# A change to a kernel

A Trainium2 kernel in raw Bass. Each change is traced through the code before it is run; then its result is given, and at the end why.

## The inputs

From the reference program:

~~~python
kernel_name = 'mk_vit_tower_d1_tok_img4096_r4_6351e1'
~~~

The reference program's inputs, by name, type and shape:

~~~text
x: float32 [32, 128, 64, 2]
L0_tok_log_dt: float32 [128]
L0_tok_B: float32 [128, 64, 2]
L0_tok_inv_A_real: float32 [128, 64]
L0_tok_A_imag: float32 [128, 64]
L0_attn_weight: float32 [1024, 1024]
L0_attn_bias: float32 [1024]
L0_ffn_W: float32 [1024, 1024]
L0_ffn_b: float32 [1024]
L0_ffn_A: float32 [4, 8, 1024]
L0_ffn_Bm: float32 [4, 1024, 8]
L0_ffn_Wr: float32 [4, 1024]
~~~

## The kernel

This version passes the check below. Parts that the changes do not touch are left out, as marked.

~~~python
from contextlib import ExitStack
from math import factorial, log, pi
import concourse.bass as bass
from concourse import mybir
F32 = mybir.dt.float32
F32R = mybir.dt.float32r
F16 = mybir.dt.float16
BF16 = mybir.dt.bfloat16
U32 = mybir.dt.uint32
U16 = mybir.dt.uint16
ALU = mybir.AluOpType
ACT = mybir.ActivationFunctionType
# ... lines 13 to 15 left out
L = 1024
# ... lines 17 to 19 left out
KB = L // P
HT = 8
TT = HT * C
TILES = H // HT
SUB = TT // P
HS = P // C
KL = 3 * ER + 2
HALF = L // 2
# ... lines 28 to 57 left out
FIRST = 2
ACT_FROM = 6
A11, A12, S1, S2, S4, S3, A22 = range(7)
FORMS = 7
EACH = 8
LOWERED = 6
T1, T3, T2, T4 = range(4)
# ... lines 65 to 68 left out
def program(nc, x, log_dt, B, inv_A_real, A_imag, attn_w, attn_b, ffn_w, ffn_b, lora_a, lora_b,
            gate_w, out):
    with ExitStack() as ctx:
# ... lines 72 to 114 left out
        residual = sb("residual", [P, 2, SUB, L])
# ... lines 116 to 119 left out
        forms = sb("forms", [P, FORMS, HALF])
        junk = sb("junk", [P, L], BF16)
        stat_1 = sb("stat_1", [P, 8])
        stat_2 = sb("stat_2", [P, 8])
# ... lines 124 to 140 left out
        m_mean, m_eps, m_bias, m_eps_sum = (m_scale[:, k:k + 1] for k in range(4, 8))
# ... lines 142 to 153 left out
        def by_token(buffer, part):
            return buffer.bitcast(F16).rearrange("p (s l) -> p s l", s=2)[:, part, :]
        def x1_part(part, home):
            return home.bitcast(F16).rearrange("p (s k t) -> p s k t", s=2, k=KB)[:, part, :, :]
        def x1_home(t, i):
            homes = {(0, 1): x2[:, 1, :], (FIRST + 1, 0): residual[:, 1, 0, :]}
            return homes[t, i] if isinstance(t, int) and (t, i) in homes else x1[:, :]
        def x2_part(i, part):
            return x2[:, i, :].bitcast(F16).rearrange("p (s k t) -> p s k t", s=2, k=KB)[:, part, :, :]
        def form_part(f, part):
            return forms[:, f, :].bitcast(F16).rearrange("p (s k t) -> p s k t", s=2, k=KB // 2)[:, part, :, :]
        def form_rows(f):
            return {A11: xn[:, 0:HALF], A12: xn[:, HALF:L], A22: xn_b[:, HALF:L], S1: form_sum[:, :],
                    S2: xn_b[:, 0:HALF], S4: xn[:, HALF:L], S3: form_sum[:, :]}[f]
        def form_slot(f):
            return {A11: 0, A12: 1, A22: 2, S1: 3, S2: 0, S4: 1, S3: 3}[f]
        def again_rows(j):
            return last_again if j == 3 else again
        def again_half(j, a, column):
            if j == 3:
                return last_again[a][:, 2 * column:2 * column + 2, :]
            return again[a][:, column * HALF:(column + 1) * HALF]
        def sum_rows(j, f):
            return {T1: again_half(j, 0, 0), T3: again_half(j, 1, 0), T2: again_half(j, 1, 1), T4: again_half(j, 0, 1)}[f]
# ... lines 178 to 184 stand in the diff
        ps_g1 = ctx.enter_context(nc.psum_tensor("ps_g1", [P, 2, HALF], F32))
        ps_g2 = ctx.enter_context(nc.psum_tensor("ps_g2", [P, 2, HALF], F32))
        ps_a = ctx.enter_context(nc.psum_tensor("ps_a", [P, 2, HALF], F32))
        ps_x = ctx.enter_context(nc.psum_tensor("ps_x", [P, HALF], F32))
        ps_p = ctx.enter_context(nc.psum_tensor("ps_p", [P, HALF], F32))
        def whole(ps):
            return ps[:, :, :].rearrange("p a b -> p (a b)")
        bank_a, bank_b, bank_c = ps_g2[:, 0, :], ps_g2[:, 1, :], ps_x[:, :]
# ... lines 193 to 243 left out
        s_ssq1, s_ssq2 = sem("square_sum1_ready"), sem("square_sum2_ready")
        s_log1, s_log2 = sem("log_var1_ready"), sem("log_var2_ready")
        s_y1, s_y2 = sem("rstd_guess1_ready"), sem("rstd_guess2_ready")
# ... lines 247 to 249 left out
        s_lo1, s_lo2 = sem("x1_lo_ready"), sem("x2_lo_ready")
        s_x1, s_x2 = sem("x1_transposed"), sem("x2_transposed")
        s_g1 = sem("attn_product_done")
        s_h2 = sem("h2_ready")
# ... lines 254 to 260 left out
        s_out = [sem("result_stored_0"), sem("result_stored_1")]
        s_again, s_sum = sem("ffn_weight_rows_loaded_again"), sem("weight_sums_ready")
        s_sum_hi, s_sum_lo, s_sum_t = sem("weight_sums_hi"), sem("weight_sums_lo"), sem("weight_sums_transposed")
# ... lines 264 to 266 left out
        s_form_t = [sem(f"x2_form_{f}_transposed") for f in range(FORMS)]
        s_product, s_taken = sem("ffn_partial_product_done"), sem("ffn_partial_product_taken")
# ... lines 269 to 354 left out
        def _(sp):
# ... lines 356 to 364 left out
            def turn_x(T):
                sp.wait_ge(s_xh, SUB * (T - BY_PE + 1))
                sp.wait_ge(s_xt_sb, T)
                sp.dma_start_transpose(x_halves_t.rearrange("p i q k -> p (i q) k"),
                                       x_halves.rearrange("p i q k -> p (i q k)")).then_inc(s_xht, 16)
# ... lines 370 to 386 left out
            def turn_x1(t, i):
# ... lines 388 to 390 left out
                elif isinstance(t, int) and (t, i) == (FIRST + 1, 0):
                    sp.wait_ge(s_out[0], 64 * FIRST)
# ... lines 393 to 395 left out
                sp.dma_start_transpose(x1_part(0, home), by_token(x1_tok[:, :], 0)).then_inc(s_x1, 16)
                sp.wait_ge(s_lo1, 2 * t + i + 1)
                sp.dma_start_transpose(x1_part(1, home), by_token(x1_tok[:, :], 1)).then_inc(s_x1, 16)
# ... lines 399 to 402 left out
            def turn_lora_b():
                sp.wait_ge(s_lbn, 3)
                sp.dma_start_transpose(lb[:, :, :], lbn_rows.bitcast(F16)).then_inc(s_lbt, 16)
            def turn_x2(t, i):
                if (t, i) == (0, 1):
                    sp.wait_ge(s_g1, 2)
# ... lines 409 to 413 left out
            def store_rows(t, i, p):
                for q in range(HS):
                    sp.dma_start(out_rows[HT * t + HS * i + q, :, :], residual[q * C:(q + 1) * C, p, i, :])\
                        .then_inc(s_out[i], 16)
# ... lines 418 to 420 left out
            def store_pair(t, i, p):
                sp.wait_ge(s_taken, EACH * (t - FIRST) + (5, 8)[i])
                store_rows(t, i, p)
            def load_again(j):
                if j == 3:
                    sp.wait_ge(s_g2, 2 * FIRST)
                else:
# ... lines 428 to 439 stand in the diff
                        sum_tok(j, f)).then_inc(s_sum_t, 16)
            def turn_form(t, f, lowered, used):
# ... lines 442 to 449 stand in the diff
                    forms[:, f, :].bitcast(F16).rearrange("p (a t) -> p a t", t=P),
                    form_tok[:, form_slot(f), :, :].rearrange("p s l -> p (s l)")).then_inc(s_form_t[f], 16)
            def turn_first_forms(t):
                turn_form(t, A11, 1, 1)
                turn_form(t, A12, 1, 2)
            def turn_second_forms(t):
                turn_form(t, S1, 3, 2)
                turn_form(t, A22, 2, 7)
            def turn_third_forms(t):
                turn_form(t, S2, 4, 3)
                turn_form(t, S4, 5, 5)
            def turn_pair_lora(t):
                if isinstance(t, int) and t == FIRST:
                    sp.wait_ge(s_g2, 2 * FIRST)
                else:
                    sp.wait_ge(s_product, EACH * (t - FIRST))
# ... lines 466 to 513 left out
            turn_sums(0)
# ... lines 515 to 517 left out
            turn_lora(1, 0)
            turn_x2(1, 1)
            turn_x(3)
            turn_sums(1)
            load_again(2)
            store(1, 0)
# ... lines 524 to 543 stand in the diff
                turn_first_forms(t)
                if turns:
                    turn_x1(t + 1, 0)
                if loads:
# ... lines 548 to 554 stand in the diff
            step(TILES - 1, 1, loads=False, turns=False)
            turn_third_forms(TILES - 1)
            turn_form(TILES - 1, S3, 6, 6)
            store_pair(TILES - 2, 1, 0)
            turn_pair_lora(TILES - 1)
            store_pair(TILES - 1, 0, 1)
            t, tau = TILES - 1, TILES - 1 - FIRST
            for o in range(2):
                sp.wait_ge(s_taken, EACH * tau + 7 + o)
                for q in range(HS if o == 0 else 2):
                    sp.dma_start(out_rows[HT * t + HS + q, :, o * HALF:(o + 1) * HALF],
                                 residual[q * C:(q + 1) * C, 1, 1, o * HALF:(o + 1) * HALF]).then_inc(s_out[1], 16)
            sp.wait_ge(s_out[0], 64 * TILES)
            sp.wait_ge(s_out[1], 64 * (TILES - 1) + 128)
        @block.tensor
        def _(pe):
            def turn_x(T):
                pe.wait_ge(s_x, 64 * T + 64)
                at_least(pe, s_xt_sb, T)
                for part in range(2):
                    for i in range(SUB):
                        rows = x_raw[:, i, :, :].rearrange("p d (n r) -> p r (d n)", r=2)[:, part, :]
                        mm = pe.transpose(ps_x[:, part * TT + i * P:part * TT + (i + 1) * P], rows,
                                          ident[:, :])
                mm.then_inc(s_xt, 1)
            def s4(T, i):
                whole_words = isinstance(T, int) and 2 * T + i < WHOLE
# ... lines 582 to 597 left out
            def attn_part(t, i, ks, halves=(0, 1), ps=ps_g1):
                for k in ks:
                    for part, ws in ((0, wa_hi), (0, wa_lo), (1, wa_hi)):
                        for o in halves:
                            mm = pe.matmul(ps[:, o, :], x1_part(part, x1_home(t, i))[:, k, :], ws[:, k, o * HALF:(o + 1) * HALF],
                                           start=k == 0 and part == 0 and ws is wa_hi,
                                           stop=k == KB - 1 and part == 1)
                return mm
            def attn(t, i):
                pe.wait_ge(s_x1, 32 * (2 * t + i + 1))
                at_least(pe, s_h2, 2 * t + i)
                attn_part(t, i, range(KB)).then_inc(s_g1, 1)
# ... lines 610 to 698 left out
            pe.wait_ge(s_x1, 32)
# ... lines 700 to 704 left out
            attn_part(0, 0, range(KB), (1,)).then_inc(s_g1, 1)
            turn_x(1)
            turn_lora_a()
            pe.wait_ge(s_x1, 64)
            attn_part(0, 1, range(0, 6), ps=ps_g2)
            attn_part(0, 1, range(6, KB), ps=ps_g2).then_inc(s_g1, 1)
# ... lines 711 to 716 left out
            pe.wait_ge(s_h2, 2)
# ... lines 718 to 725 left out
            def step(t, i, ahead=False):
                b = before(t, i)
                s4(*after(t, i))
                attn(t, i)
                project(*b)
                ffn_part(*b, range(KB))
                if ahead:
                    s4(t + 1, i)
                ffn_end(*b)
            def add_form(bank, f, weights, start):
                for k in range(KB // 2):
                    for part, w in ((0, 0), (0, 1), (1, 0)):
                        mm = pe.matmul(bank, form_part(f, part)[:, k, :], weights(w, k),
                                       start=start and k == 0 and part == 0 and w == 0,
                                       stop=k == KB // 2 - 1 and part == 1, skip_group_check=True)
                return mm
# ... lines 742 to 744 left out
            def plain(row, column):
                def weights(w, k):
                    return (wf_hi, wf_lo)[w][:, KB // 2 * row + k, column * HALF:(column + 1) * HALF]
                return weights
# ... lines 749 to 752 left out
            def project_pair(t):
                tau = t - FIRST
                for f in (A11, A12, S1, A22):
                    pe.wait_ge(s_form_t[f], 16 * tau + 16)
                if isinstance(t, int) and t == FIRST:
                    pe.wait_ge(s_proj_sum, 4 * FIRST)
                    pe.wait_ge(s_wg_gap, 5)
                else:
                    pe.wait_ge(s_pair_sum, 2 * tau)
                for i, first, second in ((0, A11, A12), (1, S1, A22)):
# ... lines 763 to 772 left out
            def product_1(t):
                pe.wait_ge(s_form_t[A11], 16 * (t - FIRST) + 16)
                if isinstance(t, int) and t == FIRST:
                    pe.wait_ge(s_result, 2 * FIRST)
                else:
                    pe.wait_ge(s_taken, EACH * (t - FIRST))
                add_form(bank_a, A11, plain(0, 0), True).then_inc(s_product, 1)
            def product_2(t):
                pe.wait_ge(s_form_t[A12], 16 * (t - FIRST) + 16)
                if not isinstance(t, int) or t > FIRST:
                    pe.wait_ge(s_taken, EACH * (t - FIRST) - 1)
                add_form(bank_b, A12, plain(1, 0), True)
# ... lines 785 to 809 stand in the diff
                pe.wait_ge(s_taken, EACH * (t - FIRST) + 6)
                add_lora(bank_a, 1, 1).then_inc(s_product, 1)
            def pair_step(t):
                s4(t, 1)
                last_lora(t - 2)
                attn(t, 0)
# ... lines 816 to 820 left out
                if not isinstance(t, int) or t < TILES - 1:
                    s4(t + 1, 0)
                attn(t, 1)
                second_products(t - 1)
            step(1, 0)
            step(1, 1)
            step(2, 0, ahead=True)
            attn(2, 1)
            attn(3, 0)
            s4(3, 1)
            product_1(2)
            project_pair(2)
# ... lines 833 to 841 stand in the diff
            pair_step(t)
            last_lora(t - 1)
            product_2(t)
            product_1(t)
            project_pair(t)
            product_5(t)
            product_6(t)
            second_products(t)
            last_lora(t)
        @block.scalar
        def _(act):
# ... lines 853 to 857 left out
            def split_x(T):
                act.wait_ge(s_x, 32 * T + 32 * (BY_PE + 1))
                if not isinstance(T, int):
                    act.wait_ge(s_xht, 16 * (T - BY_PE))
                for i in range(SUB):
                    words = x_raw[:, i, 0, :].bitcast(U16).rearrange("p (n q) -> p q n", q=4)
                    act.activation(x_halves[:, i, :, :].rearrange("p q (d n) -> p q d n", d=2),
                                   words.unsqueeze(2).broadcast_to((P, 4, 2, N)), ACT.Copy).then_inc(s_xh, 1)
            def join_x(T):
                act.wait_ge(s_xht, 16 * (T - BY_PE + 1))
                act.wait_ge(s_terms, 4 * T)
                words = x_t[:, :, :].bitcast(U16).rearrange("p r (i k s) -> p i r s k", i=SUB, s=2)
                for i in range(SUB):
                    a = act.activation(words[:, i, :, :, :],
                                       x_halves_t[:, i, :, :].rearrange("p (r s) k -> p r s k", s=2), ACT.Copy)
                a.then_inc(s_xt_sb, 1)
            def phases(T, i):
                at_least(act, s_frac, 2 * T + i)
                for k in range(HS):
                    a = act.activation(phase[:, k, :], steps_b[:, :], ACT.Identity,
                                       scale=z_turn[:, bass.ds(T * HT + HS * i + k, 1)], bias=quarter[:, :])
                a.then_inc(s_quarter, 1)
            def decays(T, i):
                at_least(act, s_u, 2 * T + i)
                for k in range(HS):
                    a = act.activation(decay[:, k, :], steps_b[:, :], ACT.Exp,
                                       scale=z_re[:, bass.ds(T * HT + HS * i + k, 1)])
                a.then_inc(s_decay, 1)
            def sines(T, i):
                act.wait_ge(s_frac, 2 * T + i + 1)
                act.activation(turn[:, :, :], turn[:, :, :], ACT.Sin, scale=-BELOW_TWO_PI).then_inc(s_sin, 1)
                act.preload_act_table_set("natural_log_exp_and_others")
            def high_u(T, i):
                act.wait_ge(s_u, 2 * T + i + 1)
                act.wait_ge(s_s4, 2 * T + i - 1)
                act.activation(u_split[:, i, 0, :, :], turn[:, :, :], ACT.Copy).then_inc(s_u_hi, 1)
            def high_m(T, i):
                act.wait_ge(s_m, 2 * T + i + 1)
                act.wait_ge(s_s4, 2 * T + i - 1)
                act.activation(m_split[:, i, 0, :, :], m[:, :, :], ACT.Copy).then_inc(s_m_hi, 1)
            def square_1(T, i):
                act.wait_ge(s_nm1, 2 * T + i + 1)
                act.activation(junk[:, :], whole(ps_a), ACT.Square, bias=stat_1[:, 1:2],
                               accum_out=stat_1[:, 2:3]).then_inc(s_ssq1, 1)
            def square_2(t, i, p):
                act.wait_ge(s_nm2, 2 * t + i + 1)
                act.activation(junk[:, :], residual[:, p, i, :], ACT.Square, bias=stat_2[:, 1:2],
                               accum_out=stat_2[:, 2:3]).then_inc(s_ssq2, 1)
            def rstd_guess(T, i, stat, ready, log, done, added=eps[:, :]):
                act.wait_ge(ready, 2 * T + i + 1)
                act.activation(stat[:, 3:4], stat[:, 2:3], ACT.Ln, bias=added, scale=1 / L).then_inc(log, 1)
                act.wait_ge(log, 2 * T + i + 1)
                act.activation(stat[:, 4:5], stat[:, 3:4], ACT.Exp, scale=-0.5).then_inc(done, 1)
            def high_1(T, i):
                J = 2 * T + i
                if by_act(T, i):
                    act.wait_ge(s_shift, J + 1 - ACT_FROM)
                    act.wait_ge(s_lo1, J)
                    act.activation(y[:, :], whole(ps_a), ACT.Identity, scale=stat_1[:, 7:8], bias=stat_1[:, 0:1])\
                        .then_inc(s_xn1, 1)
                act.wait_ge(s_xn1, J + 1)
                at_least(act, s_x1, 32 * (2 * T + i))
                act.activation(by_token(x1_tok[:, :], 0), y[:, :], ACT.Copy).then_inc(s_hi1, 1)
# ... lines 921 to 1007 left out
            decays(1, 0)
            ffn_hi(11, 12, 13)
            phases(1, 0)
            copy_x(1)
            ffn_hi(14)
            square_2(0, 0, 0)
            rstd_guess(0, 0, stat_2, s_ssq2, s_log2, s_y2)
# ... lines 1015 to 1019 left out
            sines(1, 0)
            phases(1, 1)
            square_2(0, 1, 0)
            rstd_guess(0, 1, stat_2, s_ssq2, s_log2, s_y2)
            gate_exp(0, 0)
            square_1(1, 0)
            rstd_guess(1, 0, stat_1, s_ssq1, s_log1, s_y1, m_eps)
            high_2(0, 1)
            decays(1, 1)
            high_1(1, 0)
            sines(1, 1)
            copy_x(2)
            decays(2, 0)
            phases(2, 0)
            def pair_exp(t):
                act.wait_ge(s_pair_soft, 7 * (t - FIRST) + 2)
# ... lines 1036 to 1047 stand in the diff
                act.wait_ge(s_xn2, 2 * t + 1)
                if isinstance(t, int) and t == FIRST:
                    act.wait_ge(s_x2, 64 * FIRST)
                else:
                    act.wait_ge(s_form_t[S2], 16 * (t - FIRST))
                    act.wait_ge(s_form_t[S4], 16 * (t - FIRST))
                act.activation(form_tok[:, 0:2, 0, :], xn[:, :].rearrange("p (a l) -> p a l", a=2), ACT.Copy)\
                    .then_inc(s_form_hi, 1)
            def high_form(t, f, ready):
                tau = t - FIRST
                if f == A22:
                    act.wait_ge(s_xn2, 2 * t + 2)
                    if isinstance(t, int) and t == FIRST:
                        act.wait_ge(s_sum_lo, 12)
                    else:
                        act.wait_ge(s_form_t[A22], 16 * tau)
                else:
                    act.wait_ge(s_form, 4 * tau + ready)
                    if f == S1:
                        at_least(act, s_form_t[S3], 16 * tau)
                    else:
                        act.wait_ge(s_form_t[{S2: A11, S4: A12, S3: S1}[f]], 16 * tau + 16)
                act.activation(form_tok[:, form_slot(f), 0, :], form_rows(f), ACT.Copy).then_inc(s_form_hi, 1)
            def step(t, i, waves):
                n = after(t, i)
                square_1(*n)
                rstd_guess(*n, stat_1, s_ssq1, s_log1, s_y1, m_eps)
                if waves:
# ... lines 1076 to 1079 left out
                square_2(t, i, t % 2)
                rstd_guess(t, i, stat_2, s_ssq2, s_log2, s_y2)
                gate_exp(*before(t, i))
                if waves:
                    high_u(t + 1, i)
                high_2(t, i)
            def waves_ahead(T, i):
                phases(T, i)
                decays(T, i)
            def first_half(t, p, waves=True, paired=True, sums=False):
                square_1(t, 1)
                rstd_guess(t, 1, stat_1, s_ssq1, s_log1, s_y1, m_eps)
                if paired:
                    high_form(t - 1, S2, 2)
                    high_form(t - 1, S4, 3)
                if waves:
                    high_m(t + 1, 0)
                high_1(t, 1)
                if waves:
                    sines(t + 1, 0)
                    phases(t + 1, 1)
                square_2(t, 0, p)
                rstd_guess(t, 0, stat_2, s_ssq2, s_log2, s_y2)
                if paired:
                    pair_exp(t - 1)
                else:
                    gate_exp(t - 1, 1)
                if waves:
# ... lines 1108 to 1117 stand in the diff
                    high_m(t + 1, 1)
                    high_1(t + 1, 0)
                    sines(t + 1, 1)
                    if x:
                        split_x(t + 2)
                square_2(t, 1, p)
                rstd_guess(t, 1, stat_2, s_ssq2, s_log2, s_y2)
                if waves:
# ... lines 1126 to 1136 stand in the diff
            step(1, 1, True)
            split_x(3)
            high_sums(1)
            waves_ahead(3, 0)
# ... lines 1141 to 1152 stand in the diff
            t = TILES - 2
            first_half(t, 0)
            decays(t + 1, 1)
            second_half(t, 0, x=False)
            t = TILES - 1
            first_half(t, 1, waves=False)
            second_half(t, 1, waves=False)
            high_form(t, S2, 2)
            high_form(t, S4, 3)
            high_form(t, S3, 4)
            pair_exp(t)
            act.wait_ge(s_taken, EACH * (t - FIRST) + 8)
            for q in range(2, HS):
                act.dma_start(out_rows[HT * t + HS + q, :, HALF:L], residual[q * C:(q + 1) * C, 1, 1, HALF:L])\
                    .then_inc(s_out[1], 16)
        @block.gpsimd
        def _(pool):
# ... lines 1170 to 1205 left out
            pool.partition_all_reduce(m_top[:, 2:4], m_top[:, 0:2], P, bass.bass_isa.ReduceOp.max)\
                .then_inc(s_m_top, 1)
            top_over_partitions(0)
            top_over_partitions(1)
            pool.iota(standard[:, :], pattern=[[1, 1]], base=0, channel_multiplier=0,
                      allow_small_or_imprecise_dtypes=True)
# ... lines 1212 to 1218 stand in the diff
                                          (T4, low_2, low_2, high_2)):
                    at_least(pool, s_sum, 4 * j + f)
                    pool.tensor_tensor(out_, less, of, ALU.subtract).then_inc(s_sum, 1)
            def add_first_form(t):
                tau = t - FIRST
                pool.wait_ge(s_xn2, 2 * t + 2)
                if not isinstance(t, int) or t > FIRST:
                    pool.wait_ge(s_form_lo, LOWERED * tau)
# ... lines 1227 to 1233 stand in the diff
                pool.wait_ge(s_form_lo, LOWERED * tau + 1)
                pool.wait_ge(s_form, 4 * tau + 2)
                pool.tensor_tensor(xn[:, HALF:L], xn[:, HALF:L], xn_b[:, 0:HALF], ALU.subtract).then_inc(s_form, 1)
                if beside:
                    pool.wait_ge(s_g1, 2 * t + 3)
                pool.wait_ge(s_form_lo, LOWERED * tau + 3)
                pool.tensor_tensor(form_sum[:, :], xn_b[:, HALF:L], xn_b[:, 0:HALF], ALU.subtract).then_inc(s_form, 1)
# ... lines 1241 to 1248 left out
            add_other_forms(TILES - 1, beside=False)
        @block.vector
        def _(dve):
# ... lines 1252 to 1258 left out
            def round_turns(T, i):
                J = 2 * T + i
                dve.wait_ge(s_quarter, J + 1)
                if isinstance(T, int):
                    at_least(dve, s_s4, min(J, WHOLE))
                dve.tensor_scalar(turn[:, :, :], phase[:, :, :], MAGIC, MAGIC, ALU.add, ALU.subtract)\
                    .then_inc(s_round, 1)
                dve.wait_ge(s_round, J + 1)
                dve.tensor_tensor(turn[:, :, :], turn[:, :, :], phase[:, :, :], ALU.subtract).then_inc(s_frac, 1)
            def make_u(T, i):
                dve.wait_ge(s_sin, 2 * T + i + 1)
                dve.wait_ge(s_decay, 2 * T + i + 1)
                dve.scalar_tensor_tensor(out=turn[:, :, :], in0=decay[:, :, :], scalar=USCALE, in1=turn[:, :, :],
                                         op0=ALU.mult, op1=ALU.mult).then_inc(s_u, 1)
            def low_u(T, i):
                dve.wait_ge(s_u_hi, 2 * T + i + 1 - WHOLE)
                dve.tensor_tensor(u_split[:, i, 1, :, :], turn[:, :, :], u_split[:, i, 0, :, :], ALU.subtract)\
                    .then_inc(s_u_lo, 1)
# ... lines 1277 to 1302 left out
            def make_m(T, i):
# ... lines 1304 to 1319 left out
            def low_m(T, i):
                dve.wait_ge(s_m_hi, 2 * T + i + 1 - WHOLE)
                dve.tensor_tensor(m_split[:, i, 1, :, :], m[:, :, :], m_split[:, i, 0, :, :], ALU.subtract)\
                    .then_inc(s_m_lo, 1)
            def keep_h(T, i):
                J = 2 * T + i
                dve.wait_ge(s_s4, J + 1)
                dve.scalar_tensor_tensor(out=h_tok[:, i, :], in0=whole(ps_a), scalar=m_unscale, in1=bias_bc[:, :],
                                         op0=ALU.mult, op1=ALU.add, accum_out=stat_1[:, 0:1]).then_inc(s_htok, 1)
                dve.wait_ge(s_htok, J + 1)
                dve.tensor_scalar(stat_1[:, 1:2], stat_1[:, 0:1], m_mean, m_bias, ALU.mult, ALU.add)\
                    .then_inc(s_nm1, 1)
# ... lines 1332 to 1342 left out
            def normalise_1(T, i):
                J = 2 * T + i
                newton(J, stat_1, s_y1, s_nw1, m_eps_sum)
                if by_act(T, i):
                    dve.tensor_scalar(stat_1[:, 0:1], stat_1[:, 1:2], stat_1[:, 7:8], None, ALU.mult)\
                        .then_inc(s_shift, 1)
                    return
                at_least(dve, s_lo1, J)
                dve.tensor_scalar(y[:, :], whole(ps_a), stat_1[:, 1:2], stat_1[:, 7:8],
                                  ALU.add, ALU.mult).then_inc(s_xn1, 1)
            def low_1(T, i):
                dve.wait_ge(s_hi1, 2 * T + i + 1)
                at_least(dve, s_x1, 32 * (2 * T + i))
                dve.tensor_tensor(by_token(x1_tok[:, :], 1), y[:, :], by_token(x1_tok[:, :], 0), ALU.subtract)\
                    .then_inc(s_lo1, 1)
# ... lines 1358 to 1363 stand in the diff
                                         in1=h_tok[:, i, :], op0=ALU.mult, op1=ALU.add,
                                         accum_out=stat_2[:, 0:1]).then_inc(s_h2, 1)
                dve.wait_ge(s_h2, j + 1)
                dve.tensor_scalar(stat_2[:, 1:2], stat_2[:, 0:1], -1 / L, None, ALU.mult).then_inc(s_nm2, 1)
            def normalise_2(t, i, p=0):
                j = 2 * t + i
                newton(j, stat_2, s_y2, s_nw2)
                if isinstance(t, int) and t <= FIRST:
# ... lines 1372 to 1374 left out
                if isinstance(t, int) and t == FIRST and i:
                    dve.wait_ge(s_sum_lo, 12)
                normal = xn_b if i and not (isinstance(t, int) and t < FIRST) else xn
                dve.tensor_scalar(normal[:, :], residual[:, p, i, :], stat_2[:, 1:2], stat_2[:, 7:8], ALU.add, ALU.mult)\
# ... lines 1379 to 1413 left out
            def finish(t, i):
                dve.wait_ge(s_g2, 2 * t + i + 1)
                dve.scalar_tensor_tensor(out=residual[:, t % 2, i, :], in0=whole(ps_g2), scalar=unscale[:, 1:2],
                                         in1=residual[:, t % 2, i, :], op0=ALU.mult, op1=ALU.add).then_inc(s_result, 1)
# ... lines 1418 to 1591 left out
            dve.wait_ge(s_lo1, 1)
# ... lines 1593 to 1602 left out
            normalise_1(0, 1)
            lora_scales()
            low_1(0, 1)
# ... lines 1606 to 1608 left out
            keep_h2(0, 0)
            round_turns(1, 0)
            normalise_2(0, 0)
# ... lines 1612 to 1618 left out
            make_m(1, 0)
            make_u(1, 0)
            dve.wait_ge(s_wf_0, 32)
            keep_h2(0, 1, ps=ps_g2)
            gate_begin(0, 0)
            keep_h(1, 0)
            gate_end(0, 0)
            normalise_2(0, 1)
            normalise_1(1, 0)
            round_turns(1, 1)
            low_1(1, 0)
# ... lines 1630 to 1637 stand in the diff
                        .then_inc(s_sum_lo, 1)
            def difference_of_lora_a():
                low, high = wg[:, 0:KB // 2, :, :], wg[:, KB // 2:KB, :, :]
                dve.wait_ge(s_lbt, 16)
                dve.wait_ge(s_wg_lo, 1)
                dve.tensor_tensor(wg_gap, high[:, :, 0, :], low[:, :, 0, :], ALU.subtract).then_inc(s_wg_gap, 1)
# ... lines 1644 to 1652 left out
            def low_first(t):
                dve.wait_ge(s_form_hi, LOWERED * (t - FIRST) + 1)
                dve.tensor_tensor(form_tok[:, 0:2, 1, :], xn[:, :].rearrange("p (a l) -> p a l", a=2),
                                  form_tok[:, 0:2, 0, :], ALU.subtract).then_inc(s_form_lo, 1)
            def low_form(t, f, ready):
                dve.wait_ge(s_form_hi, LOWERED * (t - FIRST) + ready)
                dve.tensor_tensor(form_tok[:, form_slot(f), 1, :], form_rows(f), form_tok[:, form_slot(f), 0, :],
                                  ALU.subtract).then_inc(s_form_lo, 1)
            def take(t, bank, place, made, order):
                dve.wait_ge(s_product, EACH * (t - FIRST) + made)
                at_least(dve, s_taken, EACH * (t - FIRST) + order)
                dve.scalar_tensor_tensor(out=place, in0=bank, scalar=unscale[:, 1:2], in1=place, op0=ALU.mult,
                                         op1=ALU.add).then_inc(s_taken, 1)
            def take_p1(t, p):
                take(t, bank_a, quadrant(p, 0, 0), 1, 0)
            def take_p5(t, p):
                take(t, bank_c, quadrant(p, 1, 1), 2, 1)
            def take_p6(t, p):
                take(t, bank_a, quadrant(p, 0, 1), 3, 2)
            def end_11(t, p):
                take(t, bank_b, quadrant(p, 0, 0), 4, 3)
            def end_12(t, p):
                take(t, bank_c, quadrant(p, 0, 1), 5, 4)
            def take_p7(t, p):
                take(t, bank_a, quadrant(p, 1, 0), 6, 5)
            def end_21(t, p):
                take(t, bank_b, quadrant(p, 1, 0), 7, 6)
            def end_22(t, p):
                take(t, bank_a, quadrant(p, 1, 1), 8, 7)
            def pair_gate_begin(t):
                tau = t - FIRST
                both = ps_p[:, 0:4 * G].rearrange("p (i a g) -> p i a g", i=SUB, a=2)
                dve.wait_ge(s_pair, tau + 1)
                dve.tensor_scalar(proj_pair[:, :, :], both[:, :, 0, :], lora_down, None, ALU.mult).then_inc(s_pair_sum, 1)
                dve.wait_ge(s_pair_sum, 2 * tau + 1)
                dve.scalar_tensor_tensor(out=proj_pair[:, :, :], in0=both[:, :, 1, :], scalar=lora_down,
                                         in1=proj_pair[:, :, :], op0=ALU.mult, op1=ALU.add).then_inc(s_pair_sum, 1)
                dve.wait_ge(s_pair_sum, 2 * tau + 2)
                dve.tensor_reduce(stat_p[:, 0, :], proj_pair[:, :, ER:G], AX.X, ALU.max).then_inc(s_pair_soft, 1)
                dve.wait_ge(s_pair_soft, 7 * tau + 1)
                dve.tensor_scalar(stat_p[:, 1, :], stat_p[:, 0, :], gate_unscale, -1.0, ALU.mult, ALU.mult)\
                    .then_inc(s_pair_soft, 1)
            def pair_gate_end(t):
                tau = t - FIRST
                dve.wait_ge(s_pair_exp, 2 * tau + 2)
                dve.reciprocal(stat_p[:, 3, :], stat_p[:, 2, :]).then_inc(s_pair_soft, 1)
                dve.wait_ge(s_pair_soft, 7 * tau + 3)
# ... lines 1700 to 1705 left out
                dve.wait_ge(s_pair_soft, 7 * tau + 5)
                if isinstance(t, int) and t == FIRST:
                    dve.wait_ge(s_lora_t, 32 * FIRST)
                else:
                    dve.wait_ge(s_pair_t, 16 * tau)
                dve.tensor_copy(lora_split_pair[:, :, 0:2 * ER].rearrange("p i (a b) -> p i a b", a=2),
                                lora_pair[:, :, :].unsqueeze(2).broadcast_to((P, SUB, 2, ER))).then_inc(s_pair_soft, 1)
                dve.wait_ge(s_pair_soft, 7 * tau + 6)
                dve.tensor_tensor(lora_split_pair[:, :, 2 * ER:3 * ER], lora_pair[:, :, :],
                                  lora_split_pair[:, :, 0:ER], ALU.subtract).then_inc(s_pair_soft, 1)
            def step(t, i):
# ... lines 1717 to 1731 left out
            def next_h(T, i, t, k, following):
# ... lines 1733 to 1741 left out
            def pair_step(t, p, ended=True, following=True):
# ... lines 1743 to 1765 left out
                take_p5(t - 1, 1 - p)
                low_first(t)
                take_p6(t - 1, 1 - p)
                if following:
                    next_h(t + 1, 0, t, 1, True)
                keep_h2(t, 1, p)
                if following:
                    make_u(t + 1, 1)
                end_11(t - 1, 1 - p)
                normalise_2(t, 1, p)
                end_12(t - 1, 1 - p)
                take_p7(t - 1, 1 - p)
                if following:
                    low_u(t + 1, 1)
                low_form(t, A22, 2)
                low_form(t, S1, 3)
                end_21(t - 1, 1 - p)
            step(1, 0)
            low_sums(0)
            difference_of_lora_a()
            step(1, 1)
            low_sums(1)
            finish(1, 0)
            next_h(2, 1, 2, 0, True)
            keep_h2(2, 0, 0)
            make_u(3, 0)
            gate_begin(1, 1)
# ... lines 1793 to 1815 stand in the diff
            pair_step(TILES - 2, 0)
            t = TILES - 1
            pair_step(t, 1, following=False)
            end_22(t - 1, 0)
            low_form(t, S2, 4)
            low_form(t, S4, 5)
            low_form(t, S3, 6)
            take_p1(t, 1)
            pair_gate_begin(t)
            pair_gate_end(t)
            take_p5(t, 1)
            take_p6(t, 1)
            end_11(t, 1)
            end_12(t, 1)
            take_p7(t, 1)
            end_21(t, 1)
# ... lines 1832 to 1848 left out
~~~

## The check

Each version is built for the chip and then run in the instruction-level simulator with its race detector on. The run must end, and the outputs must be finite and agree with the reference within bounds. A version can fail by a data race, a semaphore race, a deadlock, NaN or inf, wrong values, a read of memory that it has not written, or a refusal by the build. The simulator fills memory that was never written with NaN and refuses most reads of bytes that still belong to an earlier tile.

## Change 1, to the kernel above

~~~diff
--- before.py
+++ after.py
@@ -178,7 +178,7 @@
         def sum_tok(j, f):
             if f == T1:
                 return params[:, HALF:L].bitcast(F16)
-            return forms[:, S2 if f == T4 and j == 3 else 3 + f, :].bitcast(F16)
+            return (residual[:, 1, 1, 0:HALF] if f == T4 and j == 3 else forms[:, 3 + f, :]).bitcast(F16)
         def sum_part(j, f, part):
             flat = sum_tok(j, f)[:, part * HALF:(part + 1) * HALF]
             return flat.rearrange("p (a b) -> p a b", b=HALF // 2) if j == 3 else flat
@@ -428,12 +428,12 @@
                     at_least(sp, s_sum_lo, 4 * j)
                 for half in range(2):
                     sp.dma_start(again_rows(j)[half], ffn_rows[j + KB // 2 * half]).then_inc(s_again, 16)
-            def turn_sums(j):
+            def turn_sums(j, chosen=(T1, T3, T2, T4)):
                 if j == 0:
                     sp.wait_ge(s_wf_0, 32)
                     sp.wait_ge(s_wf[0], 96)
                     sp.wait_ge(s_wf[1], 128)
-                for f in (T1, T3, T2, T4):
+                for f in chosen:
                     sp.wait_ge(s_sum_lo, 4 * j + f + 1)
                     sp.dma_start_transpose(
                         combined[:, f, :, :, j * P:(j + 1) * P].rearrange("p s k o -> p (s k) o"),
@@ -442,8 +442,8 @@
                 sp.wait_ge(s_form_lo, LOWERED * (t - FIRST) + lowered)
                 if isinstance(t, int) and t == FIRST:
                     sp.wait_ge(s_g2, 2 * FIRST - 1 if f <= A12 else 2 * FIRST)
-                    if f >= S2:
-                        sp.wait_ge(s_sum_t, 192 if f == A22 else 256)
+                    if f > S2:
+                        sp.wait_ge(s_sum_t, {A22: 192, S4: 224, S3: 240}[f])
                 else:
                     sp.wait_ge(s_product, EACH * (t - FIRST - 1) + used)
                 sp.dma_start_transpose(
@@ -524,20 +524,23 @@
             load_x(4)
             turn_x1(2, 1)
             turn_lora(1, 1)
-            turn_sums(2)
+            turn_first_forms(2)
             load_again(3)
             turn_x1(3, 0)
-            turn_first_forms(2)
+            turn_x(4)
+            turn_sums(2)
             store(1, 1)
-            turn_x(4)
+            turn_sums(3, (T1, T3, T2))
             turn_second_forms(2)
-            turn_sums(3)
-            def step(t, p, stored=True, loads=True, turns=True):
+            turn_third_forms(2)
+            turn_sums(3, (T4,))
+            def step(t, p, stored=True, loads=True, turns=True, third=True):
                 if stored:
                     store_pair(t - 2, 1, p)
                 if loads:
                     load_x(t + 2)
-                turn_third_forms(t - 1)
+                if third:
+                    turn_third_forms(t - 1)
                 turn_x1(t, 1)
                 turn_pair_lora(t - 1)
                 turn_form(t - 1, S3, 6, 6)
@@ -548,7 +551,7 @@
                     turn_x(t + 2)
                 store_pair(t - 1, 0, 1 - p)
                 turn_second_forms(t)
-            step(3, 1, stored=False)
+            step(3, 1, stored=False, third=False)
             for t in range(4, TILES - 2):
                 step(t, t % 2)
             step(TILES - 2, 0, loads=False)
@@ -785,25 +788,32 @@
             def product_5(t):
                 pe.wait_ge(s_form_t[S1], 16 * (t - FIRST) + 16)
                 if isinstance(t, int) and t == FIRST:
-                    pe.wait_ge(s_sum_t, 256)
+                    pe.wait_ge(s_sum_t, 208)
                 add_form(bank_c, S1, added(T1), True).then_inc(s_product, 1)
             def product_6(t):
                 pe.wait_ge(s_form_t[S2], 16 * (t - FIRST) + 16)
                 pe.wait_ge(s_taken, EACH * (t - FIRST) + 1)
+                if isinstance(t, int) and t == FIRST:
+                    pe.wait_ge(s_sum_t, 240)
                 add_form(bank_a, S2, added(T2), False).then_inc(s_product, 1)
-            def second_products(t):
+            def product_3(t):
+                pe.wait_ge(s_form_t[S4], 16 * (t - FIRST) + 16)
+                pe.wait_ge(s_taken, EACH * (t - FIRST) + 2)
+                add_form(bank_c, S4, plain(1, 1), False)
+            def second_products(t, third=True):
                 tau = t - FIRST
                 pe.wait_ge(s_pair_t, 16 * tau + 16)
                 add_lora(bank_b, 0, 0).then_inc(s_product, 1)
-                pe.wait_ge(s_form_t[S4], 16 * tau + 16)
-                pe.wait_ge(s_taken, EACH * tau + 2)
-                add_form(bank_c, S4, plain(1, 1), False)
+                if third:
+                    product_3(t)
                 add_lora(bank_c, 0, 1).then_inc(s_product, 1)
                 pe.wait_ge(s_form_t[S3], 16 * tau + 16)
                 pe.wait_ge(s_taken, EACH * tau + 3)
                 add_form(bank_a, S3, added(T3), False).then_inc(s_product, 1)
                 pe.wait_ge(s_form_t[A22], 16 * tau + 16)
                 pe.wait_ge(s_taken, EACH * tau + 4)
+                if isinstance(t, int) and t == FIRST:
+                    pe.wait_ge(s_sum_t, 256)
                 add_form(bank_b, A22, added(T4), True)
                 add_lora(bank_b, 1, 0).then_inc(s_product, 1)
             def last_lora(t):
@@ -833,9 +843,13 @@
             product_2(2)
             product_5(2)
             product_6(2)
+            product_3(2)
+            pe.wait_ge(s_x1, 32 * (2 * 3 + 1 + 1))
+            pe.wait_ge(s_h2, 2 * 3 + 1)
+            attn_part(3, 1, range(0, KB // 2))
             s4(4, 0)
-            attn(3, 1)
-            second_products(2)
+            attn_part(3, 1, range(KB // 2, KB)).then_inc(s_g1, 1)
+            second_products(2, third=False)
             with pe.Fori(4, TILES - 1) as t:
                 pair_step(t)
             t = TILES - 1
@@ -1036,12 +1050,14 @@
                 for i in range(SUB):
                     act.activation(gates_pair[:, i, :], proj_pair[:, i, ER:G], ACT.Exp, scale=gate_unscale,
                                    bias=stat_p[:, 1, i:i + 1], accum_out=stat_p[:, 2, i:i + 1]).then_inc(s_pair_exp, 1)
-            def high_sums(j):
+            def high_sums(j, chosen=(T1, T3, T2, T4)):
                 if j == 0:
                     act.wait_ge(s_lbt, 16)
-                for f in (T1, T3, T2, T4):
+                for f in chosen:
                     act.wait_ge(s_sum, 4 * j + f + 1)
                     at_least(act, s_sum_t, 64 * j)
+                    if j == 3 and f == T4:
+                        act.wait_ge(s_out[1], 64 * FIRST)
                     act.activation(sum_part(j, f, 0), sum_rows(j, f), ACT.Copy, scale=scale[:, 1:2])\
                         .then_inc(s_sum_hi, 1)
             def high_first(t):
@@ -1108,10 +1124,10 @@
                     high_u(t + 1, 0)
                 if paired:
                     high_form(t - 1, S3, 4)
+                high_first(t)
                 if sums:
                     high_sums(2)
-                high_first(t)
-            def second_half(t, p, waves=True, sums=False, x=True):
+            def second_half(t, p, waves=True, x=True):
                 if waves:
                     square_1(t + 1, 0)
                     rstd_guess(t + 1, 0, stat_1, s_ssq1, s_log1, s_y1, m_eps)
@@ -1126,11 +1142,42 @@
                     high_u(t + 1, 1)
                 high_form(t, A22, 0)
                 high_form(t, S1, 1)
-                if sums:
-                    high_sums(3)
                 if waves and x:
                     join_x(t + 2)
                     waves_ahead(t + 2, 0)
+            def first_pair():
+                square_1(3, 0)
+                rstd_guess(3, 0, stat_1, s_ssq1, s_log1, s_y1, m_eps)
+                high_1(3, 0)
+                high_m(3, 1)
+                split_x(4)
+                sines(3, 1)
+                square_2(2, 1, 0)
+                rstd_guess(2, 1, stat_2, s_ssq2, s_log2, s_y2)
+                high_sums(3, (T1, T3, T2))
+                high_u(3, 1)
+                high_form(2, A22, 0)
+                high_form(2, S1, 1)
+                high_form(2, S2, 2)
+                high_form(2, S4, 3)
+                join_x(4)
+                phases(4, 0)
+                high_sums(3, (T4,))
+                square_1(3, 1)
+                rstd_guess(3, 1, stat_1, s_ssq1, s_log1, s_y1, m_eps)
+                decays(4, 0)
+                high_m(4, 0)
+                high_1(3, 1)
+                sines(4, 0)
+                phases(4, 1)
+                square_2(3, 0, 1)
+                rstd_guess(3, 0, stat_2, s_ssq2, s_log2, s_y2)
+                pair_exp(2)
+                high_u(4, 0)
+                high_form(2, S3, 4)
+                high_first(3)
+                decays(4, 1)
+                second_half(3, 1)
             step(1, 0, True)
             high_sums(0)
             waves_ahead(2, 1)
@@ -1141,12 +1188,11 @@
             join_x(3)
             first_half(2, 0, paired=False, sums=True)
             decays(3, 1)
-            second_half(2, 0, sums=True)
+            first_pair()
             def pair_step(t, p):
                 first_half(t, p)
                 decays(t + 1, 1)
                 second_half(t, p)
-            pair_step(3, 1)
             with act.Fori(2, TILES // 2 - 1) as two:
                 pair_step(2 * two, 0)
                 pair_step(2 * two + 1, 1)
@@ -1212,7 +1258,7 @@
             def sum_weights(j):
                 pool.wait_ge(s_again, 32 * j + 32)
                 if j == 3:
-                    pool.wait_ge(s_g1, 2 * FIRST + 2)
+                    pool.wait_ge(s_lo1, 2 * FIRST + 3)
                 low, high = again_half(j, 0, 0), again_half(j, 1, 0)
                 low_2, high_2 = again_half(j, 0, 1), again_half(j, 1, 1)
                 for f, out_, less, of in ((T1, low, high, low), (T3, high, high_2, high), (T2, high_2, high_2, low),
@@ -1227,7 +1273,7 @@
                 pool.tensor_tensor(form_sum[:, :], xn_b[:, 0:HALF], xn_b[:, HALF:L], ALU.add).then_inc(s_form, 1)
             def add_other_forms(t, beside=True):
                 tau = t - FIRST
-                if beside:
+                if beside and not (isinstance(t, int) and t == FIRST):
                     pool.wait_ge(s_s4, 2 * t + 4)
                 pool.wait_ge(s_form, 4 * tau + 1)
                 pool.tensor_tensor(xn_b[:, 0:HALF], form_sum[:, :], xn[:, 0:HALF], ALU.subtract).then_inc(s_form, 1)
@@ -1358,6 +1404,8 @@
             def keep_h2(t, i, p=0, ps=ps_g1):
                 j = 2 * t + i
                 dve.wait_ge(s_g1, j + 1)
+                if isinstance(t, int) and (t, i) == (FIRST + 1, 1):
+                    dve.wait_ge(s_sum_t, 256)
                 if not isinstance(t, int) or t >= 2:
                     dve.wait_ge(s_out[i], 64 * (t - 1))
                 dve.scalar_tensor_tensor(out=residual[:, p, i, :], in0=whole(ps), scalar=unscale[:, 0:1],
@@ -1630,8 +1678,8 @@
             make_m(1, 1)
             make_u(1, 1)
             low_2(0, 1)
-            def low_sums(j):
-                for f in (T1, T3, T2, T4):
+            def low_sums(j, chosen=(T1, T3, T2, T4)):
+                for f in chosen:
                     dve.wait_ge(s_sum_hi, 4 * j + f + 1)
                     dve.scalar_tensor_tensor(out=sum_part(j, f, 1), in0=sum_rows(j, f), scalar=scale[:, 1:2],
                                              in1=sum_part(j, f, 0), op0=ALU.mult, op1=ALU.subtract)\
@@ -1793,23 +1841,53 @@
             normalise_2(2, 0, 0)
             gate_end(1, 1)
             low_u(3, 0)
-            low_sums(2)
+            low_first(2)
             keep_h(3, 0)
             finish(1, 1)
+            normalise_1(3, 0)
             make_m(3, 1)
-            normalise_1(3, 0)
+            low_1(3, 0)
             round_turns(3, 1)
-            low_1(3, 0)
             low_m(3, 1)
-            low_first(2)
+            low_sums(2)
             keep_h2(2, 1, 0)
             make_u(3, 1)
             normalise_2(2, 1, 0)
+            low_sums(3, (T1, T3, T2))
             low_u(3, 1)
             low_form(2, A22, 2)
             low_form(2, S1, 3)
-            low_sums(3)
-            pair_step(3, 1, ended=False)
+            low_form(2, S2, 4)
+            low_form(2, S4, 5)
+            low_sums(3, (T4,))
+            keep_h(3, 1)
+            make_m(4, 0)
+            normalise_1(3, 1)
+            take_p1(2, 0)
+            round_turns(4, 0)
+            low_1(3, 1)
+            low_m(4, 0)
+            take_p5(2, 0)
+            keep_h2(3, 0, 1)
+            make_u(4, 0)
+            pair_gate_begin(2)
+            normalise_2(3, 0, 1)
+            pair_gate_end(2)
+            low_u(4, 0)
+            take_p6(2, 0)
+            low_form(2, S3, 6)
+            low_first(3)
+            next_h(4, 0, 3, 1, True)
+            keep_h2(3, 1, 1)
+            make_u(4, 1)
+            end_11(2, 0)
+            normalise_2(3, 1, 1)
+            end_12(2, 0)
+            take_p7(2, 0)
+            low_u(4, 1)
+            low_form(3, A22, 2)
+            low_form(3, S1, 3)
+            end_21(2, 0)
             with dve.Fori(2, TILES // 2 - 1) as two:
                 pair_step(2 * two, 0)
                 pair_step(2 * two + 1, 1)
~~~

### Trace

1. The hunks, in order.
 - `sum_tok`: T4 of j == 3 moves from `forms[:, S2]` to `residual[:, 1, 1, 0:HALF]`.
 - `turn_sums`: gains `chosen`.
 - `turn_form`: the FIRST waits on `s_sum_t` become A22 192, S4 224, S3 240, with none for S2.
 - SP main order: first forms earlier, `turn_x(4)` before `turn_sums(2)`, sums 3 split around the second and third forms. `step` gains `third`.
 - PE: `product_5` waits 208 instead of 256, `product_6` waits 240, A22/T4 waits 256. `product_3` is split off and hoisted. `attn(3, 1)` is cut around `s4(4, 0)`.
 - ACT: `high_sums` gains `chosen` and an `s_out[1]` wait. `high_first` moves before the sums. `first_pair` replaces a half and a pair step.
 - Pool: `sum_weights(3)` waits `s_lo1` 7 instead of `s_g1` 6. One `s_s4` wait goes at FIRST.
 - DVE: `keep_h2(3, 1)` waits `s_sum_t` 256. `low_sums` gains `chosen`. The first pair is written out.

2. New home of T4. Is `residual[:, 1, 1, 0:HALF]` free? It holds tile 1, half 1, last read by `store(1, 1)`. Stores (0,1) and (1,1) give `s_out[1]` 2 * 64 = 128, and ACT waits `s_out[1], 64 * FIRST` = 128 before writing the high part. The next increments come from `store_pair(2, 1, ...)`, after `s_taken` 8, so 128 has one meaning. The next writer, `keep_h2(3, 1)`, waits 256, the total of all sixteen transposes. The `x1_home` exception is `residual[:, 1, 0, :]`, other bytes. Shape: HALF fp32 words cast to F16 give L values, as the forms row did. Closed by the 128 and 256 waits.

3. Which forms rows do the sums occupy? T1 uses `params`; T3 uses 3 + 1 = 4 = S4; T2 uses 5 = S3; T4 uses 6 = A22 for j < 3. S2 (3) is no longer used, so dropping its wait is consistent. S4 must wait for T3 of j = 3, S3 for T2, and A22 only for j = 2. The intended counts are 192 + T1 + T3 = 224, plus T2 = 240, plus T4 = 256.

4. Do those counts identify their transposes? Each adds 16 on `s_sum_t`. For A22's 192: `high_sums(3)` has `at_least(act, s_sum_t, 64 * j)` = 192 before any j = 3 row is made, so 192 is reached before j = 3 adds anything. Good.

5. For `product_5`, 208: it needs T1 of j = 3. SP issues T1, T3, T2 in one loop; between them stands only `sp.wait_ge(s_sum_lo, 4 * j + f + 1)`, that is 13, 14, 15. Those come from DVE's `low_sums(3, (T1, T3, T2))`, which waits `s_sum_hi` 13, 14, 15. ACT's `high_sums` waits `s_sum` 13, 14, 15 and `s_sum_t` 192 for each f. None of them waits for 208 or 224. Hence T3 can be issued while T1 is in flight, and T2 too. At 192 the next 16 can then come from T1, or partly from T1 and partly from T3.

6. Does order on the SP queue save it? The Trainium skill's DMA page says completion is not FIFO per issuing engine, and that two DMAs in flight on one semaphore can fill each other's count; it advises one semaphore per in-flight slot. For transposes it warns of corruption across different streams only, which does not apply here, and it gives no completion order within one stream. So 208 does not prove that T1 landed in `combined`, which `added(T1)` reads.

7. Does another PE wait close it? `product_5` first waits `s_form_t[S1]` >= 16. SP issues S1 after T1, T3 and T2, and `turn_form(2, S1, ...)` has no sum wait (S1 = 2 is not above S2). Before it, `project_pair(2)` waits all four first forms; A22's wait is only 192. `product_2` waits A12. Whether S1's full count closes it is left open.

8. The 224 wait has the same shape. SP reaches it with T1, T3 and T2 all issued (total 240) and T4 not yet. T1's increments with part of T3's and part of T2's can make 224 with T3 unfinished, and the S4 transpose would then write `forms[:, S4]` under T3's read. The 240 waits, by contrast, are clean before T4 is issued: T4 is issued after `turn_third_forms(2)`, which waits only 224. So T4 can also be in flight while `product_6` waits 240 for T2. The 224 wait is ambiguous, and 208 and 240 may be.

9. Was that present before? Earlier, A22's 192 was waited on with `turn_sums(3)` not yet issued, and the others used 256, the total. So every earlier wait equalled everything issued. The forms likewise have one semaphore each in `s_form_t`. The partial counts are new.

10. Deadlock? Before `turn_x(4)`, SP needs `split_x(4)`. ACT runs it after `square_1(3,0)`, `high_1(3,0)` and `high_m(3,1)`, which need DVE's `keep_h(3,0)`, `normalise_1(3,0)` and `make_m(3,1)`; those precede `low_sums(2)` on DVE. ACT reaches `high_sums(3)` after SP can do `turn_sums(2)`. PE's `product_3` waits `s_taken` 2, given by `take_p5`; before it DVE needs `low_1(3,1)` and `low_m(4,0)`, fed by `high_1(3,1)` and `high_m(4,0)`, with no need of later PE work. `attn_part(3, 1)` then waits `s_h2` 7, from `keep_h2(3, 0)`, right after `take_p5`. No cycle appears in the printed lines; Pool's main order is left out.

11. `product_3` early on bank_c: it adds to P5 after `take_p5` (`s_taken` 2), and `add_lora(bank_c, 0, 1)` follows before `end_12` reads at product 5. `s4` of that stretch has not been printed in full, but `attn_part` writes `ps_g1`, not `ps_x`. Two column halves of `attn_part(3, 1)` keep k = 0 as the start. Sound.

12. Pool's changed wait: can `sum_weights(3)` now overwrite early? Its rows were first written by `load_again(3)`, which waits `s_g2` 4, and Pool still waits `s_again` 128. The load precedes any Pool write, so the old readers are covered by the load's waits or not at all.

13. Weighing: data values would probably come out right on an in-order simulator, and the storage moves are closed. The wait 224 on SP can be met by different transposes in flight on `s_sum_t`. That holds on every schedule as a missing order. A data race on `forms[:, S4]` is its consequence. The forecast is a semaphore race, with the reservation that the detector may take one queue's DMAs as ordered.

Verdict before the run: it fails with a semaphore race (chance of passing: 36 in 100).

### Result

The version failed with a semaphore race.

~~~text
SemaphoreRace: SP (I-307) waits for semaphore $204 weight_sums_transposed >= 224, which can be met by SP (I-289) (incremented it to 208), SP (I-291) (incremented it to 224) and also by SP (I-291) (incremented it to 224), SP (I-293) (incremented it to 240): on hardware the wait may pass after either.
~~~

## Trying a fix

Step 8 found it: I-289, I-291 and I-293 are T1, T3 and T2, and I-307 is S4's wait for 224. Each transpose needs its predecessor's full count first; this also covers 208 and 240. As a precaution the moved `load_again(3)` gets the same guard on `s_again` 96.

~~~diff
--- before.py
+++ after.py
@@ -424,4 +424,5 @@
             def load_again(j):
                 if j == 3:
+                    sp.wait_ge(s_again, 32 * j)
                     sp.wait_ge(s_g2, 2 * FIRST)
                 else:
@@ -436,4 +437,6 @@
                 for f in chosen:
                     sp.wait_ge(s_sum_lo, 4 * j + f + 1)
+                    if j == 3:
+                        sp.wait_ge(s_sum_t, 64 * j + 16 * f)
                     sp.dma_start_transpose(
                         combined[:, f, :, :, j * P:(j + 1) * P].rearrange("p s k o -> p (s k) o"),
~~~

T3, T2 and T4 are now issued only after 208, 224 and 240, so every later increment follows the counted ones. Likewise the last reload follows `s_again` 96. SP waits only for transfers it has already issued, so neither wait adds a cycle. The remaining risk is a second fault in the rewritten first pair, above all in buffers whose homes are left out, such as `last_again` under Pool's changed wait. Chance of passing: 66 in 100.

The patched version passed the check.

The pass confirms that the added order clears the race on 224. It does not prove the `s_again` hunk, a guess resting on Pool's left-out order; the patched version was not run on a chip. The patch cures the fault but gives up the overlap of the j = 3 transposes. "Each transpose needs its predecessor's full count first" is too strong: consumers waiting for issued totals would do.

## Why change 1 failed

The deciding rule comes from the Trainium skill's DMA page: completion is not FIFO per issuing engine, and DMAs in flight on one semaphore can fill each other's count. By that rule the wait can also pass on a chip while T3 is unfinished; no run on a chip is shown here. Before change 1, the FIRST waits stood at issued totals: 192 before `turn_sums(3)`, otherwise 256.

The trace in hindsight. The forecast was right. Steps 5, 6 and 8 decided it, and step 8 names the very wait.

Step 9 is false in "every earlier wait equalled everything issued". `high_sums(j)` repeats its wait for `64 * j` before each row, and for j = 1 to 3 transposes of that j may be in flight at the later repeats. Those waits are safe because the rows of that j are made, and so transposed, only after ACT has seen `64 * j`.

Step 11 is false in "Two column halves of `attn_part(3, 1)`". The change cuts the product at `KB // 2` in k, and each part covers both column halves. Only the first part holds k = 0, so the start flag still falls once per column half.

The message settles the reservation of step 13: the increments of these transposes of one queue are not taken as ordered at this wait. The waits at `product_5`, `product_6` and S3, not named in the message, are covered in the patched version by the same added wait. Its pass fits step 10, which found no deadlock with Pool's main order left out, and step 11, which rested partly on unprinted `s4`.

To carry over. When a batch of DMAs on one semaphore is split so that consumers wait for partial counts, check for each wait that every increment beyond its count is ordered after the wait or after the increments that the wait counts. Later transfers may be in flight at the wait if the second holds, as at A22's 192 in step 4. Issue order on the queue does not make a partial count name particular transfers.
